# A change to a kernel

A Trainium2 kernel in Tile for eight cores. Each change is traced through the code before it is run; then its result is given, and at the end why.

## The inputs

From the reference program:

~~~python
kernel_name = 'mk_early_fusion_d1_tok_img512_r4_6033d2'
~~~

The reference program's inputs, by name, type and shape, before any split over the cores:

~~~text
x: bfloat16 [64, 3, 224, 224]
txt: bfloat16 [64, 128, 128]
L0_tok_W: bfloat16 [128, 2352]
L0_tok_b: bfloat16 [128]
L0_tok_class_token: bfloat16 [1, 128]
L0_tok_pos_embed: bfloat16 [65, 128]
L0_attn_W_qkv: bfloat16 [128, 256]
L0_attn_gn_qkv_scale: bfloat16 [256]
L0_attn_gn_qkv_bias: bfloat16 [256]
L0_attn_rel_emb: bfloat16 [32, 511]
L0_attn_gn_out_scale: bfloat16 [128]
L0_attn_gn_out_bias: bfloat16 [128]
L0_ffn_Wg: bfloat16 [128, 8]
L0_ffn_W1: bfloat16 [8, 128, 512]
L0_ffn_b1: bfloat16 [8, 512]
L0_ffn_W2: bfloat16 [8, 512, 128]
L0_ffn_b2: bfloat16 [8, 128]
~~~

## The kernel

This version passes the check below.

~~~python
from contextlib import nullcontext
import numpy as np
import ml_dtypes
from concourse import mybir, bass
AF = mybir.ActivationFunctionType
ALU = mybir.AluOpType
AX = mybir.AxisListType
F32 = mybir.dt.float32
I32 = mybir.dt.int32
BF = mybir.dt.bfloat16
L = 193
NT = 25
LI = 200
TK = 97
def input_shard_spec():
    A = ("core_a", "core_b", "hbm")
    return {"x": (A, None, None, None), "txt": (A, None, None)}
def _consts():
    p = np.arange(128)[:, None]
    n = np.arange(128)[None, :]
    ident = (p == n).astype(np.float32)
    cmat = ident - 1.0 / 128
    onesm = np.full((128, 128), 1.0 / 128, np.float32)
    maskq = (np.arange(16)[None, :] == p // 8).astype(np.float32)
    maskz = (((p % 32) // 16) == (np.arange(32)[None, :] % 2)).astype(np.float32)
    fold = np.zeros((128, 4, 2, 32), np.float32)
    r = np.arange(128)
    for hh in range(2):
        fold[r, r // 32, hh, hh * 16 + r % 16] = 1.0
    msub = ident.copy()
    msub[0, :] = -1.0
    msub[:, 0] = 0.0
    cb = np.concatenate([ident, cmat, onesm, maskq, maskz, fold.reshape(128, 256), msub], axis=1)
    g8 = (p // 8 == n // 8) / 8.0
    g4 = (p // 4 == n // 4) / 4.0
    h = (n % 64) // 8
    d = n % 8
    selq = (p == h * 16 + 8 + d).astype(np.float32)
    selk = (p == h * 16 + d).astype(np.float32)
    selb = [(p // 8 == b * 8 + n // 16).astype(np.float32) for b in range(2)]
    masks = (np.arange(8)[None, :] == p % 8).astype(np.float32)
    cf = np.concatenate([g8, g4, selq, selk], axis=1).astype(np.float32)
    cb = np.concatenate([cb] + selb + [masks], axis=1)
    return cb.astype(ml_dtypes.bfloat16), cf
def kernel(tc, ins, outs):
    nc = tc.nc
    out = outs[0]
    V, S, G, T = nc.vector, nc.scalar, nc.gpsimd, nc.tensor
    cb_np, cf_np = _consts()
    cb_d = nc.inline_tensor(cb_np, name="cbf16")
    cf_d = nc.inline_tensor(cf_np, name="cf32")
    with tc.sbuf_pool(name="cst", bufs=1) as cst, \
         tc.sbuf_pool(name="wk", bufs=1) as wk, \
         tc.tile_pool(name="dr", bufs=1, space=bass.MemoryType.DRAM) as dr, \
         tc.psum_pool(name="pa", bufs=3) as pa:
        def atile(shape, dt=F32):
            return pa.tile(shape, dt, name="a", tag="a")
        pq_cm = tc.psum_pool(name="pq", bufs=2)
        pt_cm = tc.psum_pool(name="pt", bufs=3)
        pq, ptp = pq_cm.__enter__(), pt_cm.__enter__()
        mainp = {}
        def ptile(shape, dt=F32):
            return pq.tile(shape, dt, name="q", tag="q")
        def ttile(shape, dt=F32):
            return ptp.tile(shape, dt, name="t", tag="t")
        def htile(shape, dt=F32):
            return mainp["h"].tile(shape, dt, name="h", tag="h")
        ET_ = mybir.EngineType
        man = tc.manual_schedule(engines={ET_.Activation, ET_.SP})
        man.__enter__()
        man_pe = tc.manual_schedule(engines={ET_.PE})
        man_pe.__enter__()
        su = wk
        t0_cm = tc.sbuf_pool(name="t0", bufs=1)
        t0 = t0_cm.__enter__()
        Wn = t0.tile([128, 2352], BF, name="Wn")
        xt = [t0.tile([84, 2, 8, 224], BF, name="xt", tag="xt", bufs=2) for p in range(2)]
        txt = su.tile([128, 8, 128], BF, name="txt")
        cb = cst.tile([128, cb_np.shape[1]], BF, name="cb")
        cf = cst.tile([128, 512], F32, name="cf")
        wn = cst.tile([128, 8, 32], BF, name="wn")
        pos = cst.tile([65, 128], BF, name="pos")
        pr = cst.tile([16, 128], BF, name="pr")
        RX = cst.tile([128, 217], BF, name="RX")
        RVa = t0.tile([128, 16, LI], BF, name="RVa")
        RVb = t0.tile([65, 16, LI], BF, name="RVb")
        RV0 = cst.tile([128, 4, NT, 32], BF, name="RV0")
        RV1 = cst.tile([65, 4, NT, 32], BF, name="RV1")
        W1 = t0.tile([128, 8, 512], BF, name="W1")
        W2 = cst.tile([128, 32, 128], BF, name="W2")
        W1r = t0.tile([128, 8, 512], BF, name="W1r")
        wg = cst.tile([128, 8], BF, name="wg")
        rel = ins["L0_attn_rel_emb"]
        nc.sync.dma_start(out=Wn[:], in_=ins["L0_tok_W"][:, :])
        def load_x(p, engs):
            if p >= 2:
                xt.append(t0.tile([84, 2, 8, 224], BF, name="xt", tag="xt", bufs=2))
            for b in range(2):
                for c in range(3):
                    engs[b].dma_start(out=xt[p][28 * c:28 * c + 28, b],
                                      in_=ins["x"][2 * p + b, c].rearrange("(y i) w -> i y w", i=28))
        S.dma_start(out=cb[:], in_=cb_d[:, :])
        load_x(0, (nc.sync, S))
        S.dma_start(out=pos[:], in_=ins["L0_tok_pos_embed"][:, :])
        S.dma_start(out=txt[:], in_=ins["txt"][:].rearrange("b t c -> t b c"))
        nc.sync.dma_start(out=wn[:], in_=ins["L0_attn_W_qkv"][:].rearrange("c (h t) -> c h t", h=8))
        nc.sync.dma_start(out=cf[:], in_=cf_d[:, :])
        G.dma_start(out=pr[0:1, :], in_=ins["L0_tok_class_token"][:, :])
        G.dma_start(out=pr[1:2, :], in_=ins["L0_tok_b"][:].unsqueeze(0))
        for r, nm in ((2, "L0_attn_gn_qkv_scale"), (4, "L0_attn_gn_qkv_bias")):
            v = ins[nm][:].rearrange("(o h t) -> o h t", o=1, h=8)
            dst = pr[r:r + 1, :].rearrange("o (h t) -> o h t", h=8)
            G.dma_start(out=dst[:, :, 0:8], in_=v[:, :, 8:16])
            G.dma_start(out=dst[:, :, 8:16], in_=v[:, :, 0:8])
            G.dma_start(out=pr[r + 1:r + 2, :].rearrange("o (h t) -> o h t", h=8), in_=v[:, :, 16:32])
        G.dma_start(out=pr[6:7, :], in_=ins["L0_attn_gn_out_scale"][:].unsqueeze(0))
        G.dma_start(out=pr[7:8, :], in_=ins["L0_attn_gn_out_bias"][:].unsqueeze(0))
        G.dma_start(out=pr[8:16, :], in_=ins["L0_ffn_b2"][:, :])
        G.dma_start(out=wg[:], in_=ins["L0_ffn_Wg"][:, :])
        for s in range(8):
            nc.sync.dma_start(out=RX[16 * s:16 * s + 16, :],
                        in_=bass.AP(tensor=rel, offset=25 * s, ap=[[511, 16], [1, 217]]))
        load_x(1, (nc.sync, nc.sync))
        def loads_rv():
            nc.sync.dma_start(out=RVa[:], in_=bass.AP(tensor=rel, offset=16 * 511, ap=[[1, 128], [511, 16], [1, LI]]))
            nc.sync.dma_start(out=RVb[:], in_=bass.AP(tensor=rel, offset=16 * 511 + 128, ap=[[1, 65], [511, 16], [1, LI]]))
        def loads_w1():
            nc.sync.dma_start(out=W1[:], in_=ins["L0_ffn_W1"][:].rearrange("e d f -> d e f"))
        def loads_w1r():
            nc.sync.dma_start(out=W1r[:], in_=bass.AP(tensor=ins["L0_ffn_W1"], offset=0, ap=[[0, 128], [128 * 512, 8], [1, 512]]))
        def loads_w2():
            nc.sync.dma_start(out=W2[:], in_=ins["L0_ffn_W2"][:].rearrange("e (k f) d -> f (e k) d", f=128))
        o = 0
        ident = cb[:, o:o + 128]; o += 128
        cmat = cb[:, o:o + 128]; o += 128
        onesm = cb[:, o:o + 128]; o += 128
        maskq = cb[:, o:o + 16]; o += 16
        maskz = cb[:, o:o + 32]; o += 32
        fold = cb[:, o:o + 256].rearrange("p (q k m) -> p q k m", q=4, k=2); o += 256
        msub = cb[:, o:o + 128]; o += 128
        g8, g4, selq, selk = (cf[:, 128 * k:128 * k + 128] for k in range(4))
        selb = [cb[:, o:o + 128], cb[:, o + 128:o + 256]]
        masks = cb[:, o + 256:o + 264]
        nhalf = cst.tile([128, 4], F32, name="nhalf")
        G.memset(nhalf[:], -0.5)
        ebase = cst.tile([128, 4], F32, name="ebase")
        G.memset(ebase[:], float(np.e))
        onec = cst.tile([128, 1], BF, name="onec")
        G.memset(onec[:], 1.0)
        S.preload_act_table_set("natural_log_exp_and_others")
        eps5 = cst.tile([128, 1], F32, name="eps5")
        eps4 = cst.tile([128, 1], F32, name="eps4")
        G.memset(eps5[:], 1e-5)
        G.memset(eps4[:], 1e-4)
        hT = [cst.tile([128, 2, 194], BF, name=f"hT{p}") for p in range(4)]
        XL = [cst.tile([128, 2, L], BF, name=f"XL{p}") for p in range(4)]
        LREL = [cst.tile([128, 16, LI], BF, name=f"LREL{k}") for k in range(2)]
        LQK = [cst.tile([128, 16, LI], BF, name=f"LQK{p}") for p in range(2)]
        maskqf = cst.tile([128, 16, L], BF, name="maskqf")
        QQ = [cst.tile([128, L], BF, name=f"QQ{p}") for p in range(4)]
        KR = [cst.tile([128, L], BF, name=f"KR{p}") for p in range(4)]
        VP0 = [cst.tile([128, 2, 8, 32], BF, name=f"VP0{p}") for p in range(4)]
        VP1 = [cst.tile([65, 2, 8, 32], BF, name=f"VP1{p}") for p in range(4)]
        for p in range(4):
            G.memset(VP0[p][:], 0.0)
            G.memset(VP1[p][:], 0.0)
        for p in range(4):
            G.memset(hT[p][:, :, L:194], 0.0)
        for k in range(2):
            G.memset(LQK[k][:, :, L:LI], 0.0)
        wA = cst.tile([128, 8, 16], BF, name="wA")
        wV = cst.tile([128, 8, 16], BF, name="wV")
        wQ = cst.tile([128, 8, 8], BF, name="wQ")
        wK = cst.tile([128, 8, 8], BF, name="wK")
        G.tensor_copy(wA[:, :, 0:8], wn[:, :, 8:16])
        G.tensor_copy(wA[:, :, 8:16], wn[:, :, 0:8])
        G.tensor_copy(wV[:], wn[:, :, 16:32])
        G.tensor_copy(wQ[:], wn[:, :, 0:8])
        G.tensor_copy(wK[:], wn[:, :, 8:16])
        scr = [dr.tile([2, 128, L], BF, name=f"scr{p}") for p in range(4)]
        wts = [cst.tile([128, 2, 4 * TK], BF, name=f"wt_{p}") for p in range(3)]
        hot0 = wts[2][:].rearrange("p i t -> p (i t)")[:, 0:512]
        V.memset(hot0, 0.0)
        for k in range(2):
            V.memset(LREL[k][:].rearrange("p a b -> p (a b)").bitcast(F32), 0.0)
        def warm(n):
            w = ttile([128, 512])
            for _ in range(n):
                T.matmul(w[:], lhsT=hot0[:, 0:128], rhs=hot0, start=True, stop=True)
        warm(10)
        WT = su.tile([84, 28, 128], BF, name="WT")
        Wv = Wn[:].rearrange("h (q j) -> h q j", j=28)
        def wt_part(k):
            wp = ttile([128, 1024], BF)
            for j in range(7):
                T.transpose(wp[0:84, 128 * j:128 * j + 128], Wv[:, :, 7 * k + j], ident)
            eng = V.tensor_copy if k % 2 == 0 else S.copy
            eng(WT[:, 7 * k:7 * k + 7, :], wp[0:84, 0:896].rearrange("p (j h) -> p j h", j=7))
        PT = cst.tile([128, 16], F32, name="PT")
        posT = cst.tile([128, 65], F32, name="posT")
        wgc = cst.tile([128, 8], BF, name="wgc")
        gos, gob = PT[:, 6:7], PT[:, 7:8]
        b2c = cst.tile([128, 1], F32, name="b2c")
        def params():
            ps = atile([128, 1024], BF)
            T.transpose(ps[:, 0:16], pr[:], ident[0:16, 0:16])
            T.transpose(ps[:, 16:81], pos[:], ident[0:65, 0:65])
            V.tensor_copy(PT[:], ps[:, 0:16])
            V.tensor_copy(posT[:], ps[:, 16:81])
        def params2():
            V.tensor_reduce(out=b2c[:], in_=PT[:, 8:16], axis=AX.X, op=ALU.add)
            V.tensor_scalar(out=b2c[:], in0=b2c[:], scalar1=2.0, scalar2=None, op0=ALU.mult)
            ps = atile([128, 64])
            T.matmul(ps[:, 0:8], lhsT=cmat, rhs=wg[:], start=True, stop=True)
            V.tensor_copy(wgc[:], ps[:, 0:8])
        def rsqrt(v, np_, n):
            G.tensor_tensor(out=v, in0=v, in1=nhalf[0:np_, 0:n], op=ALU.pow)
        def prep_a(p):
            h = hT[p]
            tile_ = ttile
            def words():
                tp = (tile_ if p else atile)([128, 1024], BF)
                for b in range(2):
                    T.transpose(tp[:, 128 * b:128 * b + 128], txt[:, 2 * p + b, :], ident)
                S.copy(h[:, :, 65:L], tp[:, 0:256].rearrange("p (b t) -> p b t", b=2))
            if p:
                words()
            pt = tile_([128, 2, 64])
            xv = xt[p][:].rearrange("q b y (w j) -> q (b y) w j", j=28)
            for j in range(28):
                T.matmul(pt[:].rearrange("h b (y w) -> h (b y) w", w=8), lhsT=WT[:, j, :], rhs=xv[:, :, :, j],
                         start=(j == 0), stop=(j == 27))
                if j % (14 if p == 1 else 7) == (13 if p == 1 else 6):
                    yield
            if p == 0:
                params()
                words()
            V.scalar_tensor_tensor(out=h[:, :, 1:65], in0=pt[:], scalar=PT[:, 1:2],
                                   in1=posT[:, 1:65].unsqueeze(1).to_broadcast([128, 2, 64]),
                                   op0=ALU.add, op1=ALU.mult)
            V.tensor_tensor(out=h[:, :, 0:1], in0=PT[:, 0:1].unsqueeze(1).to_broadcast([128, 2, 1]),
                            in1=posT[:, 0:1].unsqueeze(1).to_broadcast([128, 2, 1]), op=ALU.mult)
            yield
            hc = tile_([128, 2, L])
            T.matmul(hc[:], lhsT=cmat, rhs=h[:, :, 0:L], start=True, stop=True)
            sq = su.tile([128, 2, L], BF, name="sq", tag="sq", bufs=1)
            S.activation(sq[:], hc[:], AF.Square)
            yield
            va = tile_([128, 2, L])
            T.matmul(va[:], lhsT=onesm, rhs=sq[:], start=True, stop=True)
            rs = su.tile([128, 2, L], F32, name="rs", tag="rs", bufs=1)
            S.activation(rs[:], va[:], AF.Ln, bias=eps5[:])
            S.activation(rs[:], rs[:], AF.Exp, scale=-0.5)
            xl = XL[p]
            V.tensor_tensor(out=xl[:], in0=hc[:], in1=rs[:], op=ALU.mult)
            yield
        acs = {}
        def prep_b(p):
            xl = XL[p]
            def proj(w, rev):
                t = ptile([128, 2, L])
                T.matmul(t[:], lhsT=w[:].rearrange("c h e -> c (h e)"), rhs=xl[:, :, ::-1] if rev else xl[:], start=True, stop=True)
                return t
            st = wk.tile([128, 4, 6], F32, name="st", tag="st", bufs=2)
            mv = wk.tile([128, 4, 3], F32, name="mv", tag="mv", bufs=2)
            for c, w in ((0, wA), (1, wV)):
                t = proj(w, c)
                for b in range(2):
                    V.bn_stats(out=st[:, 2 * c + b], in_=t[:, b])
            for k in range(4):
                V.bn_aggr(out=mv[:, k, 0:2], in_=st[:, k])
            V.tensor_tensor(out=mv[:, :, 2], in0=mv[:, :, 0], in1=mv[:, :, 0], op=ALU.mult)
            yield
            gp = ptile([128, 64])
            T.matmul(gp[:, 0:12], lhsT=g8, rhs=mv[:].rearrange("p a b -> p (a b)"), start=True, stop=True)
            gs = wk.tile([128, 4, 3], F32, name="gs", tag="gs", bufs=2)
            V.tensor_copy(gs[:].rearrange("p a b -> p (a b)"), gp[:, 0:12])
            vg = wk.tile([128, 4], F32, name="vg", tag="vg", bufs=2)
            m2 = wk.tile([128, 4], F32, name="m2", tag="m2", bufs=2)
            V.tensor_tensor(out=m2[:], in0=gs[:, :, 0], in1=gs[:, :, 0], op=ALU.mult)
            V.tensor_tensor(out=vg[:], in0=gs[:, :, 1], in1=gs[:, :, 2], op=ALU.add)
            V.scalar_tensor_tensor(out=vg[:], in0=vg[:], scalar=1e-4, in1=m2[:], op0=ALU.add, op1=ALU.subtract)
            if True:
                S.activation(vg[:], vg[:], AF.Ln)
                S.activation(vg[:], vg[:], AF.Exp, scale=-0.5)
            else:
                rsqrt(vg[:], 128, 4)
            ac = acs[p] = wk.tile([128, 4, 2], F32, name=f"ac{p}")
            V.tensor_tensor(out=ac[:, :, 0].rearrange("p (k b) -> p k b", k=2), in0=vg[:].rearrange("p (k b) -> p k b", k=2),
                            in1=PT[:, 2:4].unsqueeze(2).to_broadcast([128, 2, 2]), op=ALU.mult)
            V.tensor_tensor(out=m2[:], in0=gs[:, :, 0], in1=ac[:, :, 0], op=ALU.mult)
            V.tensor_tensor(out=ac[:, :, 1].rearrange("p (k b) -> p k b", k=2),
                            in0=PT[:, 4:6].unsqueeze(2).to_broadcast([128, 2, 2]),
                            in1=m2[:].rearrange("p (k b) -> p k b", k=2), op=ALU.subtract)
            yield
            t = proj(wA, 0)
            qn = su.tile([128, 2, L], BF, name="qn", tag="qn", bufs=2)
            for b in range(2):
                if p >= 2:
                    S.activation(qn[:, b], t[:, b], AF.Identity, bias=ac[:, b, 1:2], scale=ac[:, b, 0:1])
                else:
                    V.tensor_scalar(out=qn[:, b], in0=t[:, b], scalar1=ac[:, b, 0:1], scalar2=ac[:, b, 1:2],
                                    op0=ALU.mult, op1=ALU.add)
            nc.sync.dma_start(out=scr[p][:].rearrange("b c t -> c b t"), in_=qn[:])
            if p < 2:
                fill_rel(p)
            gq = ptile([128, 64])
            T.matmul(gq[:, 0:4], lhsT=selq, rhs=ac[:, 0:2].rearrange("p a b -> p (a b)"), start=True, stop=True)
            T.matmul(gq[:, 4:8], lhsT=selk, rhs=ac[:, 0:2].rearrange("p a b -> p (a b)"), start=True, stop=True)
            aq = wk.tile([128, 2, 2], F32, name="aq", tag="aq", bufs=2)
            gqv = gq[:, 0:8].rearrange("p (q b c) -> p q b c", q=2, b=2)
            V.tensor_copy(aq[0:64], gqv[0:64, :, 0])
            V.tensor_copy(aq[64:128], gqv[64:128, :, 1])
            yield
            qk = ptile([128, 2, L])
            for c, w in ((0, wQ), (1, wK)):
                for b in range(2):
                    T.matmul(qk[64 * b:64 * b + 64, c], lhsT=w[:].rearrange("c h e -> c (h e)"),
                             rhs=xl[:, b, ::-1] if c else xl[:, b, :], start=True, stop=True)
            if True:
                S.activation(QQ[p][:], qk[:, 0], AF.Identity, bias=aq[:, 0, 1:2], scale=aq[:, 0, 0:1])
            else:
                V.tensor_scalar(out=QQ[p][:], in0=qk[:, 0], scalar1=aq[:, 0, 0:1], scalar2=aq[:, 0, 1:2], op0=ALU.mult, op1=ALU.add)
            V.tensor_scalar(out=KR[p][:], in0=qk[:, 1], scalar1=aq[:, 1, 0:1], scalar2=aq[:, 1, 1:2], op0=ALU.mult, op1=ALU.add)
            if p < 2:
                fill_qk(p)
            yield
        def prep_v(p):
            tile_ = atile if p else ptile
            ac = acs[p]
            t = tile_([128, 2, L])
            T.matmul(t[:], lhsT=wV[:].rearrange("c h e -> c (h e)"), rhs=XL[p][:, :, ::-1], start=True, stop=True)
            vn = su.tile([128, 2, L], BF, name="vn", tag="vn", bufs=2)
            for b in range(2):
                if p == 0:
                    S.activation(vn[:, b], t[:, b], AF.Identity, bias=ac[:, 2 + b, 1:2], scale=ac[:, 2 + b, 0:1])
                else:
                    V.tensor_scalar(out=vn[:, b], in0=t[:, b], scalar1=ac[:, 2 + b, 0:1], scalar2=ac[:, 2 + b, 1:2], op0=ALU.mult, op1=ALU.add)
            yield
            if p:
                yield 'gap'
                yield 'gap'
            vp = tile_([128, 4, 128], BF)
            for b in range(2):
                T.transpose(vp[:, b], vn[:, b, 0:128], ident)
                T.transpose(vp[0:65, 2 + b], vn[:, b, 128:L], ident)
            for b in range(2):
                for (dst, src) in ((VP0[p], vp[:, b]), (VP1[p], vp[0:65, 2 + b])):
                    for hh in range(2):
                        V.tensor_copy(dst[:, b].rearrange("p (g k) m -> p g k m", k=2)[:, :, hh, 16 * hh:16 * hh + 16],
                                      src.rearrange("p (g k d) -> p g k d", k=2, d=16)[:, :, hh])
            yield
        def fill_rel(p):
            for s in range(8):
                ni = min(25, L - 25 * s)
                nc.sync.dma_start(out=LREL[p % 2][16 * s:16 * s + 16, :, 25 * s:25 * s + ni],
                                  in_=scr[p][:, :, 25 * s:25 * s + ni].rearrange("b (h e) t -> e (b h) t", e=16))
        def fill_qk(p):
            (V if p < 1 else G).tensor_tensor(out=LQK[p % 2][:, :, 0:L], in0=QQ[p][:].unsqueeze(1).to_broadcast([128, 16, L]),
                                              in1=maskqf[:], op=ALU.mult)
        G.tensor_copy(maskqf[:], maskq.unsqueeze(2).to_broadcast([128, 16, L]))
        def relayout():
            for dst, src in ((RV0, RVa), (RV1, RVb)):
                for q in range(4):
                    for k in range(2):
                        G.tensor_copy(dst[:, q, :, 16 * k:16 * k + 16],
                                      src[:, :, 50 * q + 25 * k:50 * q + 25 * k + 25].rearrange("j d a -> j a d"))
                    yield
        Es, Ts = {}, {}
        def t_alloc(p):
            ET0 = wk.tile([128, NT, 128], BF, name="ET0", tag="ET0")
            ET1 = wk.tile([65, NT, 128], BF, name="ET1", tag="ET1")
            Z = wk.tile([128, NT, 32], BF, name="Z", tag="Z")
            Ts[p] = (ET0, ET1, Z)
        def chain_tile(p):
            return ttile if p == 0 else atile
        def flip(p, q):
            ET0, ET1, Z = Ts[p]
            E = Es[p]
            n = min(4, NT - 4 * q)
            ep = chain_tile(p)([128, 8, 128], BF)
            for k in range(n):
                T.transpose(ep[:, k], E[:, 4 * q + k, 0:128], ident)
                T.transpose(ep[0:65, 4 + k], E[:, 4 * q + k, 128:L], ident)
            V.tensor_copy(ET0[:, 4 * q:4 * q + n], ep[:, 0:n])
            (S.copy if p == 0 else V.tensor_copy)(ET1[:, 4 * q:4 * q + n], ep[0:65, 4:4 + n])
        def wve(p, q):
            ET0, ET1, Z = Ts[p]
            n = min(4, NT - 4 * q)
            wp = chain_tile(p)([128, 4, 32])
            for a in range(4 * q, 4 * q + n):
                for rv, et in ((RV0, ET0), (RV1, ET1)):
                    mv_ = et[:, a].rearrange("p (n s) -> p n s", s=8)
                    for g in range(4):
                        T.matmul(wp[32 * g:32 * g + 32, a - 4 * q].rearrange("p (n k) -> p n k", k=2), lhsT=rv[:, g, a],
                                 rhs=mv_[:, :, 2 * g:2 * g + 2], start=(et is ET0), stop=True,
                                 skip_group_check=True, tile_position=(0, 32 * g))
            V.tensor_tensor(out=Z[:, 4 * q:4 * q + n], in0=wp[:, 0:n],
                            in1=maskz.unsqueeze(1).to_broadcast([128, n, 32]), op=ALU.mult)
        def attn_t(p):
            t_alloc(p)
            for q in range(9):
                if q < 7:
                    flip(p, q)
                if q >= 2:
                    wve(p, q - 2)
                yield 'heavy'
        def first(p):
            lrel = LREL[p % 2][:].rearrange("p n i -> p (n i)").rearrange("p (n a) -> p n a", a=NT)
            lqk = LQK[p % 2][:].rearrange("p n i -> p (n i)").rearrange("p (n a) -> p n a", a=NT)
            E = Es[p] = wk.tile([128, NT, L], BF, name="E", tag="E", bufs=3)
            for g in range(13):
                n = min(2, NT - 2 * g)
                ps = atile([128, 2, L])
                for k in range(n):
                    a = 2 * g + k
                    T.matmul(ps[:, k], lhsT=lrel[:, :, a], rhs=RX[:, a:a + L], start=True, stop=False)
                    T.matmul(ps[:, k], lhsT=lqk[:, :, a], rhs=KR[p][:], start=False, stop=True)
                nm = wk.tile([128, 2], F32, name="nm", tag="nm", bufs=4)
                V.tensor_reduce(out=nm[:, 0:n], in_=ps[:, 0:n], axis=AX.X, op=ALU.max, negate=True)
                for k in range(n):
                    S.activation(E[:, 2 * g + k], ps[:, k], AF.Exp, bias=nm[:, k:k + 1])
                yield
        def attn_out(p, h2, wt):
            gaps = (5, 6, 2) if p else (2, 5, 2)
            tile_ = chain_tile(p)
            ET0, ET1, Z = Ts[p]
            RB = wk.tile([128, 2, LI], F32, name="RB", tag="RB")
            sm = tile_([128, 2, 256])
            for a in range(NT):
                T.matmul(sm[:, 0, a:a + 1], lhsT=ET0[:, a], rhs=onec[:], start=True, stop=False)
                T.matmul(sm[:, 0, a:a + 1], lhsT=ET1[:, a], rhs=onec[0:65], start=False, stop=True)
            rr = wk.tile([128, NT], F32, name="rr", tag="rr", bufs=2)
            V.reciprocal(out=rr[:], in_=sm[:, 0, 0:NT])
            rm = wk.tile([128, 8, NT], BF, name="rm", tag="rm", bufs=1)
            (V if p == 0 else G).tensor_tensor(out=rm[:], in0=rr[:].unsqueeze(1).to_broadcast([128, 8, NT]),
                            in1=masks.unsqueeze(2).to_broadcast([128, 8, NT]), op=ALU.mult)
            yield
            rb = tile_([128, 2, 256])
            for b in range(2):
                T.matmul(rb[:, b, 0:LI], lhsT=selb[b], rhs=rm[:].rearrange("p s a -> p (s a)"), start=True, stop=True)
            V.tensor_copy(RB[:], rb[:, :, 0:LI])
            yield 'av'
            st = wk.tile([128, 2, 6], F32, name="st2", tag="st2", bufs=2)
            mv = wk.tile([128, 2, 3], F32, name="mv2", tag="mv2", bufs=2)
            O = wk.tile([128, 2, LI], F32, name="O", tag="O", bufs=1)
            for b in range(2):
                av = tile_([128, 256])
                avv = av[:, 0:LI].rearrange("p (s a) -> p a s", a=NT)
                for kc in range(2):
                    for hh in range(2):
                        for g in range(4):
                            h = 2 * g + hh
                            lhsT, src = (VP0[p][:, b, h], ET0) if kc == 0 else (VP1[p][:, b, h], ET1)
                            T.matmul(avv[32 * g:32 * g + 32], lhsT=lhsT, rhs=src[:, :, 8 * (b * 8 + h):8 * (b * 8 + h) + 8],
                                     start=(kc == 0 and hh == 0), stop=True,
                                     skip_group_check=True, tile_position=(0, 32 * g))
                for hh in range(2):
                    for q in range(4):
                        for g in range(4):
                            bh = b * 8 + 2 * g + hh
                            T.matmul(avv[32 * g:32 * g + 32, :, 2 * q:2 * q + 2], lhsT=fold[:, q, hh],
                                     rhs=Z[:, :, 2 * bh:2 * bh + 2], start=False, stop=True,
                                     skip_group_check=True, tile_position=(0, 32 * g))
                V.tensor_tensor(out=O[:, b], in0=av[:, 0:LI], in1=RB[:, b], op=ALU.mult)
                V.bn_stats(out=st[:, b], in_=O[:, b, 0:L])
                V.bn_aggr(out=mv[:, b, 0:2], in_=st[:, b])
                yield
            V.tensor_tensor(out=mv[:, :, 2], in0=mv[:, :, 0], in1=mv[:, :, 0], op=ALU.mult)
            yield 'gap'
            gp = tile_([128, 64])
            T.matmul(gp[:, 0:6], lhsT=g4, rhs=mv[:].rearrange("p a b -> p (a b)"), start=True, stop=True)
            gs = wk.tile([128, 2, 3], F32, name="gs2", tag="gs2", bufs=2)
            V.tensor_copy(gs[:].rearrange("p a b -> p (a b)"), gp[:, 0:6])
            vg = wk.tile([128, 2], F32, name="vg2", tag="vg2", bufs=2)
            m2 = wk.tile([128, 2], F32, name="m22", tag="m22", bufs=2)
            V.tensor_tensor(out=m2[:], in0=gs[:, :, 0], in1=gs[:, :, 0], op=ALU.mult)
            V.tensor_tensor(out=vg[:], in0=gs[:, :, 1], in1=gs[:, :, 2], op=ALU.add)
            V.scalar_tensor_tensor(out=vg[:], in0=vg[:], scalar=1e-4, in1=m2[:], op0=ALU.add, op1=ALU.subtract)
            if p == 0:
                S.activation(vg[:], vg[:], AF.Ln)
                S.activation(vg[:], vg[:], AF.Exp, scale=-0.5)
            else:
                rsqrt(vg[:], 128, 2)
            av_ = wk.tile([128, 2], F32, name="ga", tag="ga", bufs=2)
            cv_ = wk.tile([128, 2], F32, name="gc", tag="gc", bufs=2)
            V.tensor_scalar(out=av_[:], in0=vg[:], scalar1=gos, scalar2=None, op0=ALU.mult)
            V.tensor_tensor(out=m2[:], in0=gs[:, :, 0], in1=av_[:], op=ALU.mult)
            V.tensor_scalar(out=cv_[:], in0=m2[:], scalar1=-1.0, scalar2=gob, op0=ALU.mult, op1=ALU.add)
            yield
            tmp = wk.tile([128, 2, L], F32, name="tmp", tag="tmp", bufs=1)
            for b in range(2):
                V.tensor_scalar(out=tmp[:, b], in0=O[:, b, 0:L], scalar1=av_[:, b:b + 1], scalar2=cv_[:, b:b + 1], op0=ALU.mult, op1=ALU.add)
            V.tensor_tensor(out=h2[:, :, 0:L], in0=tmp[:], in1=hT[p][:, :, 0:L], op=ALU.add)
            V.memset(h2[:, :, L:194], 0.0)
            for _ in range(gaps[0]):
                yield 'gap'
            yield 'ln2'
            tp = tile_([128, 4, 128], BF)
            lg = tile_([128, 64])
            for b in range(2):
                for k in range(2):
                    T.transpose(tp[0:TK, 2 * b + k], h2[:, b, k::2], ident)
                    T.matmul(lg[0:TK, 8 * (2 * b + k):8 * (2 * b + k) + 8], lhsT=h2[:, b, k::2], rhs=wgc[:], start=True, stop=True)
            st4 = wk.tile([128, 4, 6], F32, name="st4", tag="st4", bufs=2)
            mv4 = wk.tile([128, 4, 2], F32, name="mv4", tag="mv4", bufs=2)
            t8 = wk.tile([128, 4, 8], F32, name="t8", tag="t8", bufs=2)
            tps = wk.tile([128, 4, 128], BF, name="tps", tag="tps", bufs=1)
            V.tensor_copy(tps[0:TK], tp[0:TK])
            for k in range(4):
                V.bn_stats(out=st4[0:TK, k], in_=tps[0:TK, k])
            for k in range(4):
                V.bn_aggr(out=mv4[0:TK, k], in_=st4[0:TK, k])
            for k in range(4):
                V.max(out=t8[0:TK, k], in_=lg[0:TK, 8 * k:8 * k + 8])
            vv = wk.tile([128, 4], F32, name="vv", tag="vv", bufs=2)
            V.tensor_scalar(out=vv[0:TK], in0=mv4[0:TK, :, 1], scalar1=1e-5, scalar2=None, op0=ALU.add)
            dl = wk.tile([128, 4], F32, name="dl", tag="dl", bufs=2)
            V.tensor_tensor(out=dl[0:TK], in0=t8[0:TK, :, 1], in1=t8[0:TK, :, 0], op=ALU.subtract)
            rp = wk.tile([128, 2, 4], F32, name="rp", tag="rp", bufs=2)
            if p == 0:
                S.activation(vv[0:TK], vv[0:TK], AF.Ln)
                S.activation(vv[0:TK], vv[0:TK], AF.Exp, scale=-0.5)
                V.tensor_tensor(out=dl[0:TK], in0=dl[0:TK], in1=vv[0:TK, 0:4], op=ALU.mult)
                S.activation(dl[0:TK], dl[0:TK], AF.Exp)
                for _ in range(gaps[1]):
                    yield 'gap'
                th = wk.tile([128, 4], F32, name="th", tag="th", bufs=2)
                V.tensor_scalar(out=th[0:TK], in0=dl[0:TK], scalar1=1.0, scalar2=None, op0=ALU.add)
                V.reciprocal(out=th[0:TK], in_=th[0:TK])
                V.tensor_tensor(out=rp[0:TK, 0], in0=th[0:TK], in1=vv[0:TK, 0:4], op=ALU.mult)
                V.tensor_tensor(out=rp[0:TK, 1], in0=rp[0:TK, 0], in1=dl[0:TK], op=ALU.mult)
            else:
                rsqrt(vv[0:TK], TK, 4)
                V.tensor_tensor(out=dl[0:TK], in0=dl[0:TK], in1=vv[0:TK, 0:4], op=ALU.mult)
                hv = wk.tile([128, 2, 4], F32, name="hv", tag="hv", bufs=2)
                for i in range(2):
                    V.tensor_scalar(out=hv[0:TK, i], in0=vv[0:TK], scalar1=i - 0.5, scalar2=None, op0=ALU.mult)
                for _ in range(gaps[1] - 1):
                    yield 'gap'
                S.activation(dl[0:TK], dl[0:TK], AF.Tanh, scale=0.5)
                yield 'gap'
                for i in range(2):
                    V.scalar_tensor_tensor(out=rp[0:TK, i], in0=dl[0:TK], scalar=2.0 * i - 1.0, in1=hv[0:TK, i],
                                           op0=ALU.add, op1=ALU.mult)
            wi = wk.tile([128, 2, 4, 128], BF, name="wi", tag="wi", bufs=1)
            V.memset(wi[0:TK, :, :, 0:1], 1.0)
            for i in range(2):
                for k in range(4):
                    (G if p == 0 and k % 2 else V).tensor_scalar(out=wi[0:TK, i, k, 1:128], in0=tps[0:TK, k, 1:128], scalar1=mv4[0:TK, k, 0:1],
                                    scalar2=rp[0:TK, i, k:k + 1], op0=ALU.subtract, op1=ALU.mult)
            for _ in range(gaps[2]):
                yield 'gap'
            wtp = tile_([128, 8, TK + 1], BF)
            for i in range(2):
                for k in range(4):
                    T.transpose(wtp[:, 4 * i + k, 0:TK], wi[0:TK, i, k], ident[0:TK, 0:TK])
            V.tensor_copy(wt[:].rearrange("p i (k t) -> p (i k) t", k=4), wtp[:, :, 0:TK])
            yield
        W1p = cst.tile([128, 8, 512], BF, name="W1p")
        def prep_ffn():
            for e in range(8):
                G.tensor_tensor(out=W1p[:, e], in0=W1[:, e], in1=W1r[:, e], op=ALU.subtract)
                yield
            G.dma_start(out=W1p[0:1], in_=ins["L0_ffn_b1"][:].unsqueeze(0))
        NC4 = 4 * TK
        def ffn(p, wt, h2, snd):
            acc = mainp["o"].tile([128, NC4], F32, name="acc", tag="o")
            pend = []
            def mm2(after=None):
                ft, src = pend.pop(0)
                with tc.issue_after(after) if after is not None else nullcontext():
                    T.matmul(acc[:], lhsT=W2[:, ft], rhs=src, start=(ft == 0), stop=(ft == 31 and not pend))
            for ft in range(32):
                hp = htile([128, 2, 512])
                for i in range(2):
                    mm1 = T.matmul(hp[:, i, 0:NC4], lhsT=W1p[:, ft // 4, 128 * (ft % 4):128 * (ft % 4) + 128], rhs=wt[:, i], start=True, stop=True)
                if len(pend) > 4:
                    mm2(mm1.ins)
                hb = ff.tile([128, 2, NC4], BF, name="hb", tag="hb", bufs=6)
                S.activation(hb[:], hp[:, :, 0:NC4], AF.Gelu)
                if p == 3 and ft == 31:
                    pend += [(ft, hb[:, 0]), (ft, hb[:, 1])]
                    yield
                    break
                hs = ff.tile([128, NC4], BF, name="hs", tag="hs", bufs=7)
                (V if ft % 2 == 1 or (p == 3 and ft > 26) else G).tensor_tensor(out=hs[:], in0=hb[:, 0], in1=hb[:, 1], op=ALU.add)
                pend.append((ft, hs[:]))
                yield
            while pend:
                mm2()
            oT = ff.tile([128, 2, 2, TK], BF, name="oT", tag="oT", bufs=2)
            nb = len(snd)
            for m in range(nb):
                w = 4 // nb
                V.scalar_tensor_tensor(out=oT[:].rearrange("p b k t -> p (b k) t")[:, m * w:m * w + w],
                                       in0=acc[:].rearrange("p (k t) -> p k t", k=4)[:, m * w:m * w + w], scalar=b2c[:],
                                       in1=h2p(h2)[:, m * w:m * w + w], op0=ALU.add, op1=ALU.add)
                op = atile([128, 4, 128], BF)
                for k in range(w):
                    T.transpose(op[0:TK, k], oT[:, (m * w + k) // 2, k % 2], ident)
                V.tensor_copy(snd[m][:], op[0:TK, 0:w].rearrange("p k c -> p (k c)"))
            yield
        hperm = {}
        def h2p(h2):
            return hperm[id(h2)][:]
        def store(p, snd, rcv):
            ov = out[:].rearrange("(r q) t c -> q t r c", q=8)
            nb = len(snd)
            with tc.collective(replica_groups=[list(range(8))], shared_outs=[r[:] for r in rcv], sems=nb) as cc:
                sems = list(cc.sems)
                incs = [cc.remote_dma_broadcast_einops(rcv[m][:], snd[m][:], remote_sem=sems[m], repeat="R p f -> S p R f") for m in range(nb)]
                for m in range(nb):
                    cc.wait_inc(sems[m], incs[m], acquire=[rcv[m][:]])
            for b in range(2):
                src = rcv[b][:] if nb == 2 else rcv[0][:, :, 256 * b:256 * b + 256]
                dst = ov[2 * p + b]
                nc.sync.dma_start(out=dst[0:192].rearrange("(t k) r c -> t r k c", k=2).rearrange("t r k c -> t r (k c)"), in_=src[0:96])
                nc.sync.dma_start(out=dst[192:193], in_=src[96:97, :, 0:128])
        def run(*gens):
            gens = [iter(g) for g in gens]
            while gens:
                for g in list(gens):
                    try:
                        next(g)
                    except StopIteration:
                        gens.remove(g)
        def mix(main, side, ratio):
            acc = 0.0
            side_live = True
            for _ in main:
                acc += ratio
                while acc > 0 and side_live:
                    try:
                        acc -= 0.8 if next(side) == 'heavy' else 0.95
                    except StopIteration:
                        side_live = False
        h2s = [cst.tile([128, 2, 194], BF, name=f"h2_{p}") for p in range(3)]
        hps = [cst.tile([128, 4, TK], BF, name=f"hp_{p}") for p in range(3)]
        for k in range(3):
            hperm[id(h2s[k])] = hps[k]
        def rest(p):
            yield from attn_out(p, h2s[p % 3], wts[p % 3])
            h2 = h2s[p % 3]
            for b in range(2):
                G.tensor_copy(hps[p % 3][:, 2 * b:2 * b + 2, :], h2[:, b].rearrange("p (t k) -> p k t", k=2))
            done.add(p)
            yield
        held = []
        def until(g, mark):
            held.append(g)
            for x in g:
                yield x
                if x == mark:
                    return
        def seq(*gens):
            for g in gens:
                yield from g
        def gap(n):
            for _ in range(n):
                yield
        def filler(p):
            fill_rel(p)
            fill_qk(p)
            yield
        def both(*gens):
            live = [iter(g) for g in gens]
            while live:
                for y in list(live):
                    try:
                        yield next(y)
                    except StopIteration:
                        live.remove(y)
        def slow(g, n):
            for x in g:
                for _ in range(n):
                    yield x
        done = set()
        pa0 = prep_a(0)
        for k in range(3):
            wt_part(k)
        next(pa0)
        wt_part(3)
        run(pa0)
        loads_rv()
        load_x(2, (nc.sync, nc.sync))
        def heat(n, k):
            for _ in range(n):
                w = atile([128, 512])
                for _ in range(k):
                    T.matmul(w[:], lhsT=hot0[:, 0:128], rhs=hot0, start=True, stop=True)
                yield
        def drain(g):
            for _ in g:
                pass
        def fill(p):
            fill_rel(p)
            fill_qk(p)
            return
            yield
        def call(f):
            f()
            return
            yield
        run(seq(prep_b(0), prep_v(0)), prep_a(1), heat(0, 2))
        load_x(3, (nc.sync, nc.sync))
        pb1, pa2, pa3 = prep_b(1), prep_a(2), prep_a(3)
        run(relayout())
        params2()
        for g in (pb1, pa2, pa2, pb1, pa2, pa2, pa2):
            next(g, None)
        b2, b3 = prep_b(2), prep_b(3)
        chain0 = seq(attn_t(0), slow(rest(0), 2))
        pf = prep_ffn()
        def main():
            for k, x in enumerate(seq(first(0), first(1), first(2), first(3))):
                yield
                if k < 26:
                    w = ptile([128, 512])
                    T.matmul(w[:, 0:384], lhsT=hot0[:, 0:128], rhs=hot0[:, 0:384], start=True, stop=True)
                if k in (0, 2, 4, 6):
                    next(pb1, None)
                if k in (1, 3, 5):
                    next(pa2, None)
                if k == 0:
                    loads_w1()
                    loads_w1r()
                if 3 <= k <= 9:
                    next(pa3, None)
                if k == 10:
                    drain(pa2)
                    drain(pa3)
                    drain(pb1)
                if k in (10, 13, 16, 19):
                    next(b2, None)
                if k in (12, 15, 18, 21):
                    next(b3, None)
                if k == 16:
                    fill_rel(2)
                if k == 19:
                    fill_qk(2)
                if k == 26:
                    fill_rel(3)
                    fill_qk(3)
                    loads_w2()
                if k == 28:
                    drain(pf)
                if k >= 14:
                    next(chain0, None)
        drain(main())
        drain(chain0)
        t0_cm.__exit__(None, None, None)
        man_pe.__exit__(None, None, None)
        pt_cm.__exit__(None, None, None)
        pq_cm.__exit__(None, None, None)
        ph_cm = tc.psum_pool(name="ph", bufs=2)
        mainp["h"] = ph_cm.__enter__()
        po_cm = tc.psum_pool(name="po", bufs=1)
        mainp["o"] = po_cm.__enter__()
        ff_cm = tc.sbuf_pool(name="ff", bufs=1, reuse_waits="tile")
        ff = ff_cm.__enter__()
        def chain():
            for p in range(1, 4):
                yield from both(attn_t(p), prep_v(p))
                yield from rest(p)
        side = chain()
        for p in range(4):
            while p not in done:
                next(side)
            nb = 2 if p == 3 else 1
            snd = [ff.tile([TK, 512 // nb], BF, name="snd", tag=f"snd{nb}", bufs=2) for _ in range(nb)]
            mix(ffn(p, wts[p % 3], h2s[p % 3], snd), side, (1, 1, 1, 1)[p])
            rcv = [ff.tile([TK, 8, 512 // nb], BF, name="rcv", tag=f"rcv{nb}", bufs=2) for _ in range(nb)]
            store(p, snd, rcv)
        ff_cm.__exit__(None, None, None)
        po_cm.__exit__(None, None, None)
        ph_cm.__exit__(None, None, None)
        man.__exit__(None, None, None)
~~~

## The check

Each version is built for the chip and then run in the instruction-level simulator with its race detector on. The run must end, and the outputs must be finite and agree with the reference within bounds. A version can fail by a data race, a semaphore race, a deadlock, NaN or inf, wrong values, a read of memory that it has not written, or a refusal by the build. The simulator fills memory that was never written with NaN and refuses most reads of bytes that still belong to an earlier tile. Tile gives a tile its slot at its first write; tiles of one tag take their slots in the order in which the code first writes them, while other ready work may be reordered; a deadlock over slots is found when the kernel is built.

## Change 1, to the kernel above

~~~diff
--- before.py
+++ after.py
@@ -731,13 +731,13 @@
                     drain(pa2)
                     drain(pa3)
                     drain(pb1)
-                if k in (10, 13, 16, 19):
+                if k in (11, 14, 17, 20):
                     next(b2, None)
-                if k in (12, 15, 18, 21):
+                if k in (19, 21, 23, 25):
                     next(b3, None)
-                if k == 16:
+                if k == 17:
                     fill_rel(2)
-                if k == 19:
+                if k == 21:
                     fill_qk(2)
                 if k == 26:
                     fill_rel(3)
~~~

### Trace

1. The diff by hunk. The single hunk, inside `main()`, moves generator trips:
 - `next(b2)` from k = 10, 13, 16, 19 to 11, 14, 17, 20.
 - `next(b3)` from 12, 15, 18, 21 to 19, 21, 23, 25.
 - `fill_rel(2)` from 16 to 17 (LREL[0], scr[2]), and `fill_qk(2)` from 19 to 21 (LQK[0], QQ[2]).
 - `fill_rel(3)` and `fill_qk(3)` stay at 26. No shape, pool, tag or buffer count changes.

2. The segments of `prep_b(p)`, split at its yields:
 - Trip 1 writes `st` and `mv`.
 - Trip 2 reads `mv` and writes `acs[p]`.
 - Trip 3 writes `qn`, sends `nc.sync.dma_start(out=scr[p]...)` and writes `aq`.
 - Trip 4 reads `aq` and writes `QQ[p]` and `KR[p]`.
 After the fourth yield nothing remains. Each generator still gets four trips, so no segment is lost.

3. The k numbering. `first(p)` yields 13 times (`for g in range(13)`), and its work for trip k is traced before the body of k. So first(0) covers k = 0..12, first(1) 13..25, first(2) 26..38 and first(3) 39..51.

4. Does `fill_rel(2)` read scr[2] before it is written? At k = 17 the b2 line stands above the `fill_rel(2)` line. Trips run 11 (1), 14 (2), 17 (3), so the scr[2] write is traced first, then eight reads of it. Both are DMAs on SP, and the Trainium skill's DMA page says one queue does not order two DMAs. `scr` is, however, a tile of the DRAM pool `dr`, so the read-after-write gets a completion wait.

5. Is `fill_rel(2)` too early or too late for LREL[0]? Its old contents are last read by first(0) at k = 12, and its new contents are first read by first(2) at k = 26. Position 17 lies between. The tile's access history orders the overwrite after those matmuls. Columns 193..199 keep the initial zeros.

6. `fill_qk(2)` at 21 reads QQ[2], which b2's trip 4 writes at 20. It rewrites LQK[0], last read at 12 and next read at 26. KR[2], also from trip 20, is first read at 26. All writers precede their readers in the trace.

7. Pair 3. b3 runs at 19 (1), 21 (2), 23 (3) and 25 (4). scr[3] is written at 23 and QQ[3], KR[3] at 25; the fills come at 26. LREL[1] and LQK[1] are last read by first(1) at 25, and first(3) reads them from 39. A margin of one trip in trace order is enough, because the body of 26 follows everything from 25.

8. Can the new interleaving of b2 and b3 overfill a two-slot tag?
 - `st` and `mv`: b2's pair is written at 11 and last read at 14; b3's is written at 19. pb1 is drained at 10.
 - `aq`: b2 writes at 17 and reads at 20; b3 writes at 23 and reads at 25.
 - `gs`, `vg`, `m2` and `qn` open and finish their compute within one trip; the scr DMA that reads `qn` is traced in that same trip.
 - `ac2` and `ac3` have their own names.
 Less overlap exists here than two slots allow.

9. PSUM tag `q` has two slots. Each `ptile` of `prep_b` (t, gp, gq, qk) is written and read inside one trip, so none is held over a yield. The warm tile of each k < 26 is written and never read, and is released after its matmul. chain0, from k = 14, uses `t` through `ttile`, and `first` uses `a`; neither waits on a later `q` tile.

10. Could the manual orders on PE, Activation and SP close a cycle? They follow trace order. At k = 17 SP has the scr[2] store, waiting on the Activation writes of `qn` at 17, then the fills, which wait on that store and on first(0). At 23 comes scr[3], and at 26 `fill_rel(3)` then `loads_w2`. Activation at 25 needs PE's qk from 25 and V's `aq` from 23. Every edge points backwards in trace order.

11. Inputs of the later trips: `drain(pa2)`, `drain(pa3)` and `drain(pb1)` at k = 10 precede b2's first trip at 11 and b3's at 19, so XL[2] and XL[3] exist. prep_v(2) and prep_v(3) read `acs` long after `main` ends.

12. Weighing. No read moves ahead of its writer and no slot is held across a blocking trip. The riskiest access is `fill_rel(3)` / `fill_qk(3)` at 26, one trip behind b3's last at 25; `if k in (19, 21, 23, 25)` closes it. The forecast is a pass.

Verdict before the run: it passes the check (chance of passing: 95 in 100).

### Result

The version passed the check.

## Why change 1 passed

A near version produced NaN or inf:

~~~text
concourse.bass_interp.WorkerFailure: Worker process crashed during simulation: 1 (exit code 1), 2 (exit code 1), 3 (exit code 1), 4 (exit code 1), 5 (exit code 1), 6 (exit code 1), 7 (exit code 1), 8 (exit code 1)
Worker 1 raised bass_rust.NonfiniteError: scr2_239 has 6400 nan elements, 100%
(The other workers' errors are in this exception's `raised`, and on stderr.)
~~~

From that version to this one:

~~~diff
--- before.py
+++ after.py
@@ -736,5 +736,5 @@
                 if k in (19, 21, 23, 25):
                     next(b3, None)
-                if k == 16:
+                if k == 17:
                     fill_rel(2)
                 if k == 21:
~~~

The tightest place is `fill_rel(2)`, which reads `scr[2]`. The only writer is b2's third trip, `nc.sync.dma_start(out=scr[p][:]...)`. With b2 at `if k in (11, 14, 17, 20)`, that trip is traced at k = 17. `if k == 17: fill_rel(2)` stands below the b2 line, so all eight reads are traced after the store, with no trip to spare. `scr[2]` is a tile of pool `dr`, so the dependence becomes a wait on the store's completion.

The near version kept `if k == 16`, when b2 had made only the trips at 11 and 14. No write of `scr[2]` had been traced, so the reads had nothing to depend on. The message fits: `scr2_239 has 6400 nan elements, 100%`. A full fill slice is 2 × 128 × 25 = 6400, likely the first fill, s = 0.

The deciding rule comes from the code and Tile's tracking: a read is ordered only after writes traced before it. Before the change, b2's third trip was at 16 and stood above `fill_rel(2)` at 16, which protected it.

`fill_qk(2)` at 21 follows QQ[2] at 20; pair 3's fills at 26 follow its store at 23 and QQ[3] at 25.

The trace in hindsight. The forecast was right. Step 4 decided it: it lined up trips 11, 14, 17 with the fill at 17 and noted that the b2 line stands above the fill. Only the ranking in step 12 is false: it named the fills of pair 3 as the riskiest access, though `fill_rel(3)` at 26 has three trips after its store at 23, while `fill_rel(2)` has none; the near run broke exactly there. The pass settles, for the simulator, the doubts about slots and manual-order cycles in steps 8 to 10. A run on a chip is not run.

To carry over. When the trip numbers of a generator are shifted, recount which trip makes each store and check that every separately scheduled read of that buffer is still traced after it, including line order within the same trip.
